# A change to a kernel

A Trainium2 kernel in raw Bass for eight cores. Each change is traced through the code before it is run; then its result is given, and at the end why.

## The inputs

From the reference program:

~~~python
kernel_name = 'mk_seq_preln_d1_jaxref_1024_c8040d'
def setup_inputs(seed: int = 0):
    np.random.seed(seed)
    _w = jnp.asarray
    def _L0_attn_setup():
        import jax, jax.numpy as jnp
        import numpy as np
        HEAD = 8
        BLOCK = 64
        D_MODEL = 1024
        key = jax.random.key(seed)
        ks = jax.random.split(key, 9)
        d = D_MODEL
        s = 0.02
        return {'src': jax.random.normal(ks[0], (4, 4096, d), dtype=jnp.float32), 'Wq': jax.random.normal(ks[1], (d, d), dtype=jnp.float32) * s, 'bq': jax.random.normal(ks[2], (d,), dtype=jnp.float32) * s, 'Wk': jax.random.normal(ks[3], (d, d), dtype=jnp.float32) * s, 'bk': jax.random.normal(ks[4], (d,), dtype=jnp.float32) * s, 'Wv': jax.random.normal(ks[5], (d, d), dtype=jnp.float32) * s, 'bv': jax.random.normal(ks[6], (d,), dtype=jnp.float32) * s, 'Wo': jax.random.normal(ks[7], (d, d), dtype=jnp.float32) * s, 'bo': jax.random.normal(ks[8], (d,), dtype=jnp.float32) * s}
    _L0_attn_in = _L0_attn_setup()
    def _L0_ffn_setup():
        import jax, jax.numpy as jnp
        import numpy as np
        import math
        BETA = 0.9
        THRESHOLD = 1.0
        NUM_STEPS = 5
        ALPHA = 2.0
        @jax.custom_vjp
        def spike_fn(u):
            return (u > 0).astype(u.dtype)
        def _spike_fwd(u):
            return (spike_fn(u), u)
        def _spike_bwd(u, g):
            s = jnp.pi / 2.0 * ALPHA * u
            return (g * (ALPHA / 2.0) / (1.0 + s * s),)
        spike_fn.defvjp(_spike_fwd, _spike_bwd)
        key = jax.random.key(seed)
        k1, k2, k3 = jax.random.split(key, 3)
        n_embd = 1024
        x = jax.random.normal(k1, (4, 2048, n_embd), dtype=jnp.float32)
        W_fc = jax.random.normal(k2, (4 * n_embd, n_embd), dtype=jnp.float32) / math.sqrt(n_embd)
        W_proj = jax.random.normal(k3, (n_embd, 4 * n_embd), dtype=jnp.float32) / math.sqrt(4 * n_embd)
        return {'x': x, 'W_fc': W_fc, 'W_proj': W_proj}
    _L0_ffn_in = _L0_ffn_setup()
    _d = {
        "L0_attn_src": _L0_attn_in["src"],
        "L0_attn_Wq": _L0_attn_in["Wq"],
        "L0_attn_bq": _L0_attn_in["bq"],
        "L0_attn_Wk": _L0_attn_in["Wk"],
        "L0_attn_bk": _L0_attn_in["bk"],
        "L0_attn_Wv": _L0_attn_in["Wv"],
        "L0_attn_bv": _L0_attn_in["bv"],
        "L0_attn_Wo": _L0_attn_in["Wo"],
        "L0_attn_bo": _L0_attn_in["bo"],
        "L0_ffn_W_fc": _L0_ffn_in["W_fc"],
        "L0_ffn_W_proj": _L0_ffn_in["W_proj"],
    }
    _x0 = _d["L0_attn_src"]
    _d["L0_attn_src"] = jax.random.normal(jax.random.fold_in(jax.random.key(seed), 1), (8, 2048, 1024), dtype=_x0.dtype)
    del _x0
    return _d
~~~

## The kernel

This version passes the check below.

~~~python
from contextlib import ExitStack
import numpy as np
import concourse.bass as bass
import concourse.mybir as mybir
from concourse.bass_utils import run_bass_kernel_spmd
F32 = mybir.dt.float32
BF16 = mybir.dt.bfloat16
ALU = mybir.AluOpType
AX = mybir.AxisListType
ACT = mybir.ActivationFunctionType
T = 2048
D = 1024
F = 4096
DKS = float(128 ** (-0.5))
EPS = 1e-5
BETA = 0.9
THRESHOLD = 1.0
NUM_STEPS = 5
def spikes(y):
    f = np.float32
    mem, total = f(0.0), 0
    for _ in range(NUM_STEPS):
        reset = f(THRESHOLD) if mem - f(THRESHOLD) > 0 else f(0.0)
        mem = f(f(f(BETA) * mem) + y) - reset
        total += bool(mem - f(THRESHOLD) > 0)
    return total
def spike_levels():
    levels = []
    for k in range(1, NUM_STEPS + 1):
        lo, hi = np.float32(0.0), np.float32(4.0)
        while np.nextafter(lo, hi) < hi:
            mid = np.float32((np.float64(lo) + np.float64(hi)) / 2)
            if spikes(mid) >= k:
                hi = mid
            else:
                lo = mid
        levels.append(float(lo))
    return levels
def qk_keys(p, heads=range(8)):
    return [(kind, p, h) for h in heads for kind in "qk"]
def v_keys(p):
    return [("v", p, tt, half) for half in range(2) for tt in range(4)]
EARLY_UP = 21
def block_keys(b):
    if b == -1:
        return qk_keys(0)
    if b == 0:
        return qk_keys(1, range(4)) + v_keys(0) + qk_keys(1, range(4, 8)) + v_keys(1)
    if b < 3:
        return qk_keys(b + 1) + v_keys(b + 1)
    return [("up", 0, fc) for fc in range(EARLY_UP)]
BY_BLOCKS = (0, 3)
FIRST_SCORES = (-1, 10)
def scores_four(b, s):
    if (b, s) == FIRST_SCORES:
        return 0, 0
    return (b, s // 8) if b >= 0 and s in (0, 8) and (b, s) != (0, 0) else None
def softmax_pair(b, s):
    slots = [0, 4, 8, 12 if b == 0 else 11]
    return slots.index(s) if b >= 0 and s in slots else None
def turn_p_pair(b, s):
    slots = [2, 6, 10, 14 if b == 0 else 13] if b in BY_BLOCKS else [5, 9, 14, 17]
    return slots.index(s) if b >= 0 and s in slots else None
def values_four(b, s):
    slots = [16, 24] if b == 0 else [14 if b in BY_BLOCKS else 13, 18]
    return slots.index(s) if b >= 0 and s in slots else None
HALVED = 3
WARM, WARM_ASK, WARM_AGAIN = 30, 7, 6
def main_order():
    keys = []
    for b in range(-1, 4):
        keys += block_keys(b)
        if b >= 0:
            keys += [("o", b, tt, half) for tt in range(4) for half in range(2)]
    keys += [("up", 0, fc) for fc in range(EARLY_UP, 32)]
    for t in range(1, 4):
        keys += [("up", t, fc) for fc in range(32)]
    return {k: n for n, k in enumerate(keys)}
LN_STATS, LN_RSTD, LN_SCALE, LN_BLOCKS = 0, 1, 2, 3
EARLY_TURNS = (8, 11, 13, 15)
def ln_unit(b, s, step):
    if b == -1:
        return 4 + EARLY_TURNS.index(s - step + 3) if s - step + 3 in EARLY_TURNS else None
    first, apart = (13, 4) if b == 0 else (3, 4)
    n, rest = divmod(s - first - step, apart)
    return 4 * (b + 2) + n if b <= 2 and rest == 0 and 0 <= n < 4 else None
def ln_turn(b, s):
    return ln_unit(b, s, 3) if b == -1 else None
BY_DMA = 8
LAST = [(2, 0, 512), (2, 512, 512), (3, 0, 512), (3, 512, 256), (3, 768, 256)]
def turn_order():
    keys = [("x", 0)]
    for b in range(-1, 4):
        for s in range(len(block_keys(b))):
            if (i := ln_turn(b, s)) is not None:
                keys.append(("x", i))
            if b not in BY_BLOCKS and (j := turn_p_pair(b, s)) is not None:
                keys.append(("pt", b, j))
    return {k: n for n, k in enumerate(keys)}
def build_nc():
    nc = bass.Bass("TRN2", target_bir_lowering=False)
    x_h = nc.dram_tensor("x", [T, D], F32, kind="ExternalInput").ap()
    wq_h = nc.dram_tensor("Wq", [8, 128, 1024], F32, kind="ExternalInput").ap()
    wk_h = nc.dram_tensor("Wk", [8, 128, 1024], F32, kind="ExternalInput").ap()
    wv_h = nc.dram_tensor("Wv", [2, 128, 4096], F32, kind="ExternalInput").ap()
    wo_h = nc.dram_tensor("Wo", [128, 8192], F32, kind="ExternalInput").ap()
    bias_h = nc.dram_tensor("bqkv", [128, 24], F32, kind="ExternalInput").ap()
    bo_h = nc.dram_tensor("bo", [D], F32, kind="ExternalInput").ap()
    w1_h = nc.dram_tensor("Wfc", [8, 128, 4096], F32, kind="ExternalInput").ap()
    w2_h = nc.dram_tensor("Wpr", [8, 128, 4096], F32, kind="ExternalInput").ap()
    out_h = nc.dram_tensor("out", [T, D], F32, kind="ExternalOutput").ap()
    x2_h = nc.dram_tensor("x2", [T, D], F32, kind="Internal").ap()
    ctx = ExitStack()
    e = ctx.enter_context
    base = (nc.sbuf_base + 63) // 64 * 64
    def at(name, offset, cols, dtype):
        return nc.alloc_sbuf_tensor_at(name, [128, cols], dtype, offset=base + offset)
    W1A, WQ, WK, WV, WO = 0, 49152, 65536, 81920, 98304
    WORK = 114688
    wq_sb = at("wq_sb", WQ, 8192, BF16)
    wk_sb = at("wk_sb", WK, 8192, BF16)
    wv_sb = at("wv_sb", WV, 8192, BF16)
    wo_sb = at("wo_sb", WO, 8192, BF16)
    xnt = [at(f"xnt_{i}", WORK + 8192 * i, 4096, BF16) for i in range(2)]
    q_sb = at("q_sb", WORK + 16384, 4096, BF16)
    k_sb = at("k_sb", WORK + 24576, 4096, BF16)
    V_AT, ATTN_AT = WORK + 32768, WORK + 40960
    v_sb = at("v_sb", V_AT, 4096, BF16)
    attn_sb = at("attn_sb", ATTN_AT, 4096, BF16)
    p_sb = [at(f"p_sb_{i}", WORK + 57344 + 1024 * i, 512, BF16) for i in range(2)]
    pt_sb = [at(f"pt_sb_{i}", WORK + a, 512, BF16) for i, a in enumerate([59392, 60416, 58368, 96256])]
    bo_sb = at("bo_sb", WORK + 61440, 1024, F32)
    h_sb = [at(f"h_sb_{i}", WORK + 1024 * i, 512, BF16) for i in range(32)]
    xn2t = at("xn2t", WORK + 49152, 4096, BF16)
    blk = [at("blk_0", W1A + 32768, 4096, BF16), at("blk_1", WORK, 4096, BF16),
           at("blk_2", WORK + 57344, 4096, BF16)]
    w1_at = [W1A + 8192 * i for i in range(6)] + [WQ, WQ + 8192]
    w2_at = [WK, WK + 8192, WV, WV + 8192, V_AT, ATTN_AT, WO, WO + 8192]
    w1_sb = [at(f"w1_sb_{i}", a, 4096, BF16) for i, a in enumerate(w1_at)]
    w2_sb = [at(f"w2_sb_{i}", a, 4096, BF16) for i, a in enumerate(w2_at)]
    xs = [at(f"xs_{i}", W1A + 32768 + 4096 * i, 1024, F32) for i in range(4)]
    xl = [at(f"xl_{i}", WORK + 65536 + 4096 * i, 1024, F32) for i in range(2)]
    xr = [at(f"xr_{i}", WORK + 73728 + 4096 * i, 1024, F32) for i in range(4)]
    xn = [at(f"xn_{i}", WORK + 90112 + 2048 * i, 1024, BF16) for i in range(2)]
    e_sb = at("e_sb", WORK + 94208, 512, F32)
    acc_sb = at("acc_sb", WORK + 94208, 1024, BF16)
    SMALL = WORK + 97280
    ident = at("ident", SMALL, 128, BF16)
    bias_sb = at("bias_sb", SMALL + 256, 24, F32)
    bqs_sb = at("bqs_sb", SMALL + 352, 8, F32)
    eps_sb = at("eps_sb", SMALL + 384, 1, F32)
    stat = [at(f"stat_{i}", SMALL + 416 + 64 * i, 12, F32) for i in range(2)]
    mv = [at(f"mv_{i}", SMALL + 544 + 32 * i, 2, F32) for i in range(2)]
    lnv = [at(f"lnv_{i}", SMALL + 608 + 32 * i, 1, F32) for i in range(2)]
    rstd = [at(f"rstd_{i}", SMALL + 672 + 32 * i, 1, F32) for i in range(2)]
    nmax = at("nmax", SMALL + 736, 8, F32)
    ssum = at("ssum", SMALL + 768, 8, F32)
    rsum = at("rsum", SMALL + 800, 8, F32)
    table_sb = at("table_sb", SMALL + 832, 1, F32)
    ps_m = [e(nc.psum_tensor(f"ps_m{i}", [128, 512], F32)) for i in range(3)]
    ps_t = e(nc.psum_tensor("ps_t", [128, 1024], BF16))
    ps_y = [e(nc.psum_tensor(f"ps_y{i}", [128, 1024], F32)) for i in range(2)]
    ps_s = ps_y[0]
    ps_v = ps_y[1]
    ps_x = [None] + [y.bitcast(BF16) for y in (ps_y[0][:, 512:1024], ps_v[:, 0:512], ps_v[:, 512:1024])]
    def sem(name):
        return e(nc.semaphore(name))
    ld_xr = [sem(f"ld_xr{i}") for i in range(4)]
    ld_xs = [sem(f"ld_xs{i}") for i in range(4)]
    ld_xl = [sem(f"ld_xl{i}") for i in range(2)]
    ld_bias, ld_bo, ld_wo = sem("ld_bias"), sem("ld_bo"), sem("ld_wo")
    ld_wq = [sem(f"ld_wq{i}") for i in range(8)]
    ld_wk = [sem(f"ld_wk{i}") for i in range(8)]
    ld_wv = [sem(f"ld_wv{i}") for i in range(2)]
    ld_w1 = [sem(f"ld_w1{i}") for i in range(8)]
    ld_w2 = [sem(f"ld_w2{i}") for i in range(8)]
    st_x2 = [sem(f"st_x2{i}") for i in range(4)]
    st_out = [sem(f"st_out{i}") for i in range(4)]
    st_last = sem("st_last")
    full_m = [sem(f"full_m{i}") for i in range(3)]
    free_m = [sem(f"free_m{i}") for i in range(3)]
    full_t, free_t = sem("full_t"), sem("free_t")
    full_x, free_x = sem("full_x"), sem("free_x")
    ve_blk = sem("ve_blk")
    ld_turn = [sem(f"ld_turn{i}") for i in range(2)]
    full_s, free_s = sem("full_s"), sem("free_s")
    full_v, free_v = sem("full_v"), sem("free_v")
    full_y, free_y = sem("full_y"), sem("free_y")
    ac_ln, ac_rstd, ac_exp = sem("ac_ln"), sem("ac_rstd"), sem("ac_exp")
    ve_var, ve_xn, ve_p, ve_sq = sem("ve_var"), sem("ve_xn"), sem("ve_p"), sem("ve_sq")
    ve_pt = sem("ve_pt")
    ve_bqs, ve_eps, ve_out = sem("ve_bqs"), sem("ve_eps"), sem("ve_out")
    ve_c = sem("ve_c")
    gp_id, ve_zero, pe_warm = sem("gp_id"), sem("ve_zero"), sem("pe_warm")
    main_no = main_order()
    turn_no = turn_order()
    levels = spike_levels()
    def bank(key):
        return ps_m[main_no[key] % 3]
    def filled(key):
        return full_m[main_no[key] % 3], main_no[key] // 3 + 1
    def emptied(key):
        return free_m[main_no[key] % 3], main_no[key] // 3 + 1
    def p_buffer(p, j):
        return p_sb[0 if p in BY_BLOCKS else j % 2]
    def pt_buffer(p, j):
        return pt_sb[j if p in BY_BLOCKS else j % 2]
    def p_turned(p, j):
        if p in BY_BLOCKS:
            return ve_pt, 4 * BY_BLOCKS.index(p) + j + 1
        return free_t, turn_no[("pt", p, j)] + 1
    def scores_at(p, bl):
        return (bl % 2, bl // 2) if p in BY_BLOCKS else (bl // 4, bl % 4)
    def values_bank(h):
        return ps_v if h % 4 < 2 else ps_s
    def last_bank(piece):
        tt, first, n = piece
        return ps_m[0][:, 0:n] if piece == LAST[-1] else ps_y[tt % 2][:, first:first + n]
    def ln_source(i):
        if i < 4:
            return xr[i], (ld_xr[i], 16)
        if i < 8:
            return xs[i - 4], (ld_xs[i - 4], 16)
        return xl[i % 2], (ld_xl[i % 2], 64 * ((i - 8) // 2 + 1))
    def turned(i):
        return (full_x, i) if 1 <= i <= 3 else (full_t, turn_no[("x", i)] + 1)
    def turned_copied(i):
        return (free_x, i) if 1 <= i <= 3 else (free_t, turn_no[("x", i)] + 1)
    def turn_bank(i):
        return ps_x[i] if 1 <= i <= 3 else ps_t[:]
    def ln_tile(n):
        return xnt[n % 2] if n < 4 else xn2t
    def tokens(turned_tile, c, first, n):
        return turned_tile[:].rearrange("p (i c t) -> p i c t", i=4, c=8)[:, first:first + n, c, :]
    def tile_turned(n):
        if n < 2:
            return turned_copied(4 * n + 3)
        return ld_turn[n % 2], 256 * (n // 2)
    def blocks_of(n):
        return blk[0 if n < 4 else 1 if n == 4 else 2]
    def tensor_program(E):
        def turn_free(key):
            if turn_no[key] > 0:
                E.wait_ge(free_t, turn_no[key])
        def turn_x(i):
            E.wait_ge(ve_xn, i + 1)
            if i == 0:
                E.wait_ge(gp_id, 2)
            if i == 0 or i > 3:
                turn_free(("x", i))
            for c in range(8):
                m = E.transpose(turn_bank(i)[:, c * 128:(c + 1) * 128],
                                xn[i % 2][:, c * 128:(c + 1) * 128], ident[:])
            m.then_inc(turned(i)[0], 1)
        def main_free(key):
            if main_no[key] >= 3:
                E.wait_ge(free_m[main_no[key] % 3], main_no[key] // 3)
        def q_or_k(key):
            kind, p, h = key
            w_sb, loaded = (wq_sb, ld_wq) if kind == "q" else (wk_sb, ld_wk)
            if h == 0 and kind == "q":
                E.wait_ge(*tile_turned(p))
            if p == 0:
                E.wait_ge(loaded[h], 16)
            main_free(key)
            for c in range(8):
                k0 = h * 1024 + c * 128
                m = E.matmul(bank(key)[:], w_sb[:, k0:k0 + 128], tokens(xnt[p % 2], c, 0, 4),
                             start=(c == 0), stop=(c == 7))
            m.then_inc(filled(key)[0], 1)
        def q_or_k_half(key, half):
            kind, _, h = key
            w_sb, loaded = (wq_sb, ld_wq) if kind == "q" else (wk_sb, ld_wk)
            if half == 0:
                E.wait_ge(loaded[h], 16)
            if key == ("q", 0, 0):
                E.wait_ge(*turned_copied(2 * half))
                E.wait_ge(*turned_copied(2 * half + 1))
            for c in range(8):
                k0 = h * 1024 + c * 128
                m = E.matmul(bank(key)[:, half * 256:(half + 1) * 256], w_sb[:, k0:k0 + 128],
                             tokens(xnt[0], c, 2 * half, 2), start=(c == 0), stop=(c == 7))
            return m
        def v_group(key):
            _, p, tt, half = key
            if p == 0:
                E.wait_ge(ld_wv[half], 16)
            main_free(key)
            for c in range(8):
                k0 = half * 4096 + c * 512
                m = E.matmul(bank(key)[:],
                             xnt[p % 2][:, tt * 1024 + c * 128:tt * 1024 + (c + 1) * 128],
                             wv_sb[:, k0:k0 + 512], start=(c == 0), stop=(c == 7))
            m.then_inc(filled(key)[0], 1)
        def o_group(key):
            _, p, tt, half = key
            if tt == 0 and half == 0:
                E.wait_ge(free_v, 8 * p + 8)
                if p == 0:
                    E.wait_ge(ld_wo, 16 * 8)
            main_free(key)
            for h in range(8):
                k0 = h * 1024 + half * 512
                m = E.matmul(bank(key)[:], attn_sb[:, h * 512 + tt * 128:h * 512 + (tt + 1) * 128],
                             wo_sb[:, k0:k0 + 512], start=(h == 0), stop=(h == 7))
            m.then_inc(filled(key)[0], 1)
        def up_group(key):
            _, t, fc = key
            if fc == 0:
                E.wait_ge(*tile_turned(4 + t))
            if t == 0 and fc % 4 == 0:
                E.wait_ge(ld_w1[fc // 4], 16 * 4)
            main_free(key)
            for c in range(8):
                k0 = (fc % 4) * 1024 + c * 128
                m = E.matmul(bank(key)[:], w1_sb[fc // 4][:, k0:k0 + 128],
                             tokens(xn2t, c, 0, 4),
                             start=(c == 0), stop=(c == 7))
            m.then_inc(filled(key)[0], 1)
        def main(key):
            if key[0] in "qk":
                q_or_k(key)
            elif key[0] == "v":
                v_group(key)
            elif key[0] == "o":
                o_group(key)
            else:
                up_group(key)
        def scores(p, f):
            if f == 0 and p > 0:
                E.wait_ge(free_v, 8 * p)
            if p + f > 0:
                E.wait_ge(free_s, 4 * p + 2 * f)
            for h in range(4 * f, 4 * f + 4):
                E.wait_ge(*emptied(("q", p, h)))
                E.wait_ge(*emptied(("k", p, h)))
                for bl in sorted(range(8), key=lambda bl: scores_at(p, bl)):
                    half, col = scores_at(p, bl)
                    s0 = (h % 4) * 256 + col * 64
                    m = E.matmul(
                        ps_s[half * 64:half * 64 + 64, s0:s0 + 64],
                        q_sb[:, h * 512 + bl * 64:h * 512 + (bl + 1) * 64],
                        k_sb[:, h * 512 + bl * 64:h * 512 + (bl + 1) * 64],
                        start=True, stop=True)
                if h % 2 == 1:
                    m.then_inc(full_s, 1)
        def turn_p(p, j):
            E.wait_ge(ve_p, 4 * p + j + 1)
            turn_free(("pt", p, j))
            for i in range(4):
                m = E.transpose(ps_t[:, i * 128:(i + 1) * 128],
                                p_buffer(p, j)[:, i * 128:(i + 1) * 128], ident[:])
            m.then_inc(full_t, 1)
        def values(p, f):
            E.wait_ge(*p_turned(p, 2 * f + 1))
            E.wait_ge(*emptied(("v", p, 3, f)))
            if p + f > 0:
                E.wait_ge(free_v, 8 * p + 4 * f)
            E.wait_ge(free_s, 4 * p + 4)
            for h in range(4 * f, 4 * f + 4):
                for bl in range(8):
                    kb = (bl % 2) * 64
                    pt = pt_buffer(p, h // 2)[kb:kb + 64, :]
                    if p in BY_BLOCKS:
                        probs = pt.rearrange("p (b g t) -> p g b t", b=2, g=8)[:, (h % 2) * 4 + bl // 2, :, :]
                    else:
                        p0 = (h % 2) * 256 + (bl % 4) // 2 * 128 + (bl // 4) * 64
                        probs = pt[:, p0:p0 + 64]
                    o0 = (bl % 2) * 512 + (h % 2) * 256 + (bl // 2) * 64
                    v0 = (bl // 2) * 1024 + h * 128
                    m = E.matmul(values_bank(h)[:, o0:o0 + 64], v_sb[kb:kb + 64, v0:v0 + 128],
                                 probs, start=True, stop=True)
                if h % 2 == 1:
                    m.then_inc(full_v, 1)
        def y_free(t, tt):
            n = 4 * t + tt
            if n < 2:
                E.wait_ge(free_v, 32)
            else:
                E.wait_ge(free_y, n - 1)
        def down_step(out, t, tt, fc, first, n):
            if tt == 0 and first == 0:
                E.wait_ge(ve_sq, 32 * t + fc + 1)
                if t == 0 and fc % 4 == 0:
                    E.wait_ge(ld_w2[fc // 4], 16 * 4 if fc < 16 else 16)
            k0 = (fc % 4) * 1024 + first
            return E.matmul(out,
                            h_sb[fc][:, tt * 128:(tt + 1) * 128],
                            w2_sb[fc // 4][:, k0:k0 + n], start=(fc == 0), stop=(fc == 31))
        E.wait_ge(ve_zero, 1)
        for i in range(WARM):
            m = E.matmul(ps_m[2][:], attn_sb[:, 0:128], attn_sb[:, 0:512], start=True, stop=True)
            if i == WARM_ASK:
                m.then_inc(pe_warm, 1)
        turn_x(0)
        turn_x(1)
        for _ in range(WARM_AGAIN):
            E.matmul(ps_m[2][:], attn_sb[:, 0:128], attn_sb[:, 0:512], start=True, stop=True)
        for s, key in enumerate(block_keys(-1)[:HALVED]):
            q_or_k_half(key, 0)
            if s < 2:
                turn_x(2 + s)
        for b in range(-1, 4):
            for s, key in enumerate(block_keys(b)):
                if (i := ln_turn(b, s)) is not None:
                    turn_x(i)
                if b not in BY_BLOCKS and (j := turn_p_pair(b, s)) is not None:
                    turn_p(b, j)
                if (which := scores_four(b, s)) is not None:
                    scores(*which)
                if (f := values_four(b, s)) is not None:
                    values(b, f)
                if b == -1 and s < HALVED:
                    q_or_k_half(key, 1).then_inc(filled(key)[0], 1)
                else:
                    main(key)
            if b >= 0:
                for tt in range(4):
                    for half in range(2):
                        main(("o", b, tt, half))
        for fc in range(EARLY_UP, 32):
            main(("up", 0, fc))
        for t in range(4):
            if t > 0:
                for fc in range(32):
                    main(("up", t, fc))
            for tt in range(4):
                y_free(t, tt)
                if t == 3 and tt >= 2:
                    for piece in (piece for piece in LAST if piece[0] == tt):
                        if piece == LAST[-1]:
                            E.wait_ge(free_m[0], sum(n % 3 == 0 for n in main_no.values()))
                        for fc in range(32):
                            m = down_step(last_bank(piece), t, tt, fc, *piece[1:])
                        m.then_inc(full_y, 1)
                    continue
                for fc in range(32):
                    for half in range(2):
                        m = down_step(ps_y[tt % 2][:, half * 512:(half + 1) * 512],
                                      t, tt, fc, half * 512, 512)
                m.then_inc(full_y, 1)
    def scalar_program(E):
        def ln_rstd(i):
            E.wait_ge(ve_var, i + 1)
            E.activation(lnv[i % 2][:], mv[i % 2][:, 1:2], ACT.Ln,
                         bias=eps_sb[:, 0:1]).then_inc(ac_ln, 1)
            E.wait_ge(ac_ln, i + 1)
            E.activation(rstd[i % 2][:], lnv[i % 2][:], ACT.Exp, scale=-0.5).then_inc(ac_rstd, 1)
        def turn_copy(i):
            E.wait_ge(*turned(i))
            E.copy(ln_tile(i // 4)[:, i % 4 * 1024:(i % 4 + 1) * 1024],
                   turn_bank(i)).then_inc(turned_copied(i)[0], 1)
        def main(key):
            E.wait_ge(*filled(key))
            if key[0] == "q":
                h = key[2]
                if key == ("q", 0, 0):
                    E.wait_ge(ve_bqs, 1)
                    E.wait_ge(ld_bias, 16)
                m = E.activation(q_sb[:, h * 512:(h + 1) * 512], bank(key)[:], ACT.Identity,
                                 bias=bqs_sb[:, h:h + 1], scale=DKS)
            elif key[0] == "k":
                h = key[2]
                m = E.activation(k_sb[:, h * 512:(h + 1) * 512], bank(key)[:], ACT.Identity,
                                 bias=bias_sb[:, 8 + h:9 + h])
            elif key[0] == "v":
                v0 = key[2] * 1024 + key[3] * 512
                m = E.copy(v_sb[:, v0:v0 + 512], bank(key)[:])
            else:
                m = E.activation(h_sb[key[2]][:], bank(key)[:], ACT.Relu)
            m.then_inc(emptied(key)[0], 1)
        def exps(p, j):
            E.wait_ge(free_s, 4 * p + j + 1)
            E.activation(e_sb[:], e_sb[:], ACT.Exp).then_inc(ac_exp, 1)
        def store_x2(p, tt):
            for half in range(2):
                E.wait_ge(*emptied(("o", p, tt, half)))
            j = 4 * p + tt
            E.dma_start(out=x2_h[j * 128:(j + 1) * 128, :], in_=xr[tt][:]).then_inc(st_x2[tt], 16)
        def value_copy(p, h):
            E.wait_ge(full_v, 4 * p + h // 2 + 1)
            src = bass.AP(values_bank(h)[:].tensor, (h % 2) * 256,
                          [[1024, 128], [512, 2], [64, 4], [1, 64]])
            dst = bass.AP(attn_sb[:].tensor, h * 512, [[4096, 128], [64, 2], [128, 4], [1, 64]])
            E.activation(dst, src, ACT.Identity,
                         bias=bias_sb[:, 16 + h:17 + h]).then_inc(free_v, 1)
        E.dma_start(out=bias_sb[:], in_=bias_h).then_inc(ld_bias, 16)
        E.wait_ge(ve_eps, 1)
        E.activation(table_sb[:], eps_sb[:], ACT.Ln)
        ln_rstd(0)
        ln_rstd(1)
        turn_copy(0)
        turn_copy(1)
        ln_rstd(2)
        ln_rstd(3)
        turn_copy(2)
        turn_copy(3)
        for b in range(-1, 4):
            for s, key in enumerate(block_keys(b)):
                if (i := ln_turn(b, s)) is not None:
                    turn_copy(i)
                if (f := values_four(b, s)) is not None:
                    value_copy(b, 4 * f)
                    value_copy(b, 4 * f + 1)
                if (i := ln_unit(b, s, LN_RSTD)) is not None:
                    ln_rstd(i)
                if b < 1 or key[0] != "v":
                    main(key)
                if f is not None:
                    value_copy(b, 4 * f + 2)
                    value_copy(b, 4 * f + 3)
                if (j := softmax_pair(b, s)) is not None:
                    exps(b, j)
            if b >= 0:
                for tt in range(4):
                    store_x2(b, tt)
        for fc in range(EARLY_UP, 32):
            main(("up", 0, fc))
        for t in range(4):
            if t > 0:
                for fc in range(32):
                    main(("up", t, fc))
            if t < 3:
                i = 20 + 4 * t
                for j in range(4):
                    ln_rstd(i + j)
    def vector_program(E):
        steps = 0
        def chained(instruction):
            nonlocal steps
            steps += 1
            instruction.then_inc(ve_c, 1)
            return steps
        def ln_stats(i):
            src, loaded = ln_source(i)
            E.wait_ge(*loaded)
            chained(E.bn_stats(stat[i % 2][:, 0:6], src[:, 0:512]))
            n = chained(E.bn_stats(stat[i % 2][:, 6:12], src[:, 512:1024]))
            E.wait_ge(ve_c, n)
            E.bn_aggr(mv[i % 2][:], stat[i % 2][:]).then_inc(ve_var, 1)
        def ln_scale(i):
            src, _ = ln_source(i)
            E.wait_ge(ac_rstd, i + 1)
            if 2 <= i < BY_DMA + 2:
                E.wait_ge(*turned(i - 2))
            elif i >= BY_DMA + 2:
                E.wait_ge(ve_blk, i - 2 - BY_DMA + 1)
            E.tensor_scalar(xn[i % 2][:], src[:], mv[i % 2][:, 0:1], rstd[i % 2][:, 0:1],
                            ALU.subtract, ALU.mult).then_inc(ve_xn, 1)
        def ln_blocks(i):
            n, u = divmod(i, 4)
            if u == 0 and n in (3, 6, 7):
                E.wait_ge(*tile_turned(n - 1))
            E.wait_ge(ve_xn, i + 1)
            dst = blocks_of(n)[:].rearrange("p (a c u t) -> p c a u t", a=4, c=8, u=4)
            E.transpose(dst[:, :, :, u, :],
                        xn[i % 2][:].rearrange("p (c a t) -> p c a t", c=8, a=4)).then_inc(ve_blk, 1)
        def softmax_shift(p, j):
            s8 = ps_s[:, j % 2 * 512:(j % 2 + 1) * 512].rearrange("p (g k) -> p g k", g=8)
            E.wait_ge(full_s, 4 * p + j + 1)
            c = chained(E.tensor_reduce(nmax[:], s8, AX.X, ALU.max, negate=True))
            E.wait_ge(ve_c, c)
            E.tensor_tensor(e_sb[:].rearrange("p (g k) -> p g k", g=8), s8,
                            nmax[:].unsqueeze(2).broadcast_to([128, 8, 64]),
                            ALU.add).then_inc(free_s, 1)
        def softmax_scale(p, j):
            e8 = e_sb[:].rearrange("p (g k) -> p g k", g=8)
            E.wait_ge(ac_exp, 4 * p + j + 1)
            c = chained(E.tensor_reduce(ssum[:], e8, AX.X, ALU.add))
            E.wait_ge(ve_c, c)
            c = chained(E.reciprocal(rsum[:], ssum[:]))
            E.wait_ge(ve_c, c)
            if p in BY_BLOCKS and j > 0:
                E.wait_ge(*p_turned(p, j - 1))
            if p == 1 and j == 1:
                E.wait_ge(full_v, 4)
            E.tensor_tensor(p_buffer(p, j)[:].rearrange("p (g k) -> p g k", g=8), e8,
                            rsum[:].unsqueeze(2).broadcast_to([128, 8, 64]),
                            ALU.mult).then_inc(ve_p, 1)
        def p_turn(p, j):
            blocks = p_buffer(p, j)[:].rearrange("p (g b t) -> p g b t", g=8, b=2)
            turned = pt_buffer(p, j)[:].rearrange("p (b g t) -> p g b t", b=2, g=8)
            if p > 0:
                E.wait_ge(full_v, 4 * p)
            E.wait_ge(ve_p, 4 * p + j + 1)
            c = chained(E.transpose(turned, blocks))
            E.wait_ge(ve_c, c)
            for r in range(4):
                half, to = r % 2, r // 2 * 2 + 1 - r % 2
                m = E.transpose(turned[32 * to:32 * to + 32, :, half, :],
                                blocks[32 * r:32 * r + 32, :, 1 - half, :])
            m.then_inc(ve_pt, 1)
        def p_copy(p, j):
            E.wait_ge(full_t, turn_no[("pt", p, j)] + 1)
            E.tensor_copy(pt_buffer(p, j)[:], ps_t[:, 0:512]).then_inc(free_t, 1)
        def v_copy(key):
            _, p, tt, half = key
            E.wait_ge(*filled(key))
            v0 = tt * 1024 + half * 512
            E.tensor_copy(v_sb[:, v0:v0 + 512], bank(key)[:]).then_inc(emptied(key)[0], 1)
        def add_bo(p, tt):
            E.wait_ge(ld_xr[tt], 16 * (p + 1))
            if p == 0 and tt == 0:
                E.wait_ge(ld_bo, 16)
            return chained(E.tensor_tensor(xr[tt][:], xr[tt][:], bo_sb[:], ALU.add))
        def o_add(p, tt, added):
            E.wait_ge(ve_c, added)
            for half in range(2):
                key = ("o", p, tt, half)
                hs = slice(half * 512, (half + 1) * 512)
                E.wait_ge(*filled(key))
                E.tensor_tensor(xr[tt][:, hs], bank(key)[:], xr[tt][:, hs],
                                ALU.add).then_inc(emptied(key)[0], 1)
        def square(t, fc):
            E.wait_ge(*emptied(("up", t, fc)))
            E.tensor_tensor(h_sb[fc][:], h_sb[fc][:], h_sb[fc][:], ALU.mult).then_inc(ve_sq, 1)
        def spike_count(y, acc, x, before, last):
            if before > 0:
                E.wait_ge(ve_out, before)
            c = chained(E.tensor_single_scalar(acc, y, levels[0], ALU.is_gt))
            for level in levels[1:]:
                E.wait_ge(ve_c, c)
                m = E.scalar_tensor_tensor(acc, y, level, acc, ALU.is_gt, ALU.add)
                if level != levels[-1]:
                    c = chained(m)
            m.then_inc(free_y, 1)
            E.wait_ge(free_y, last)
            E.scalar_tensor_tensor(x, acc, 1.0 / NUM_STEPS, x, ALU.mult,
                                   ALU.add).then_inc(ve_out, 1)
        def outputs(t, tt):
            n = 4 * t + tt
            E.wait_ge(full_y, n + 1)
            E.wait_ge(ld_xr[tt], 16 * (5 + t))
            spike_count(ps_y[tt % 2][:], acc_sb[:], xr[tt][:], n, n + 1)
        E.memset(eps_sb[:], EPS).then_inc(ve_eps, 1)
        E.memset(attn_sb[:, 0:512], 0.0).then_inc(ve_zero, 1)
        ln_stats(0)
        ln_stats(1)
        ln_scale(0)
        ln_scale(1)
        ln_stats(2)
        ln_stats(3)
        ln_scale(2)
        ln_scale(3)
        E.wait_ge(ld_bias, 16)
        E.tensor_single_scalar(bqs_sb[:], bias_sb[:, 0:8], DKS, ALU.mult).then_inc(ve_bqs, 1)
        for b in range(-1, 4):
            keys = block_keys(b)
            added = {}
            for s, key in enumerate(keys):
                if (j := softmax_pair(b, s)) is not None:
                    softmax_shift(b, j)
                if (j := turn_p_pair(b, s)) is not None:
                    if b in BY_BLOCKS:
                        p_turn(b, j)
                    else:
                        p_copy(b, j)
                if (i := ln_unit(b, s, LN_SCALE)) is not None:
                    ln_scale(i)
                if b >= 0 and (i := ln_unit(b, s, LN_BLOCKS)) is not None:
                    ln_blocks(i)
                if (i := ln_unit(b, s, LN_STATS)) is not None:
                    ln_stats(i)
                if s > 0 and (j := softmax_pair(b, s - 1)) is not None:
                    softmax_scale(b, j)
                if b > 0 and key[0] == "v":
                    v_copy(key)
                if b == 3 and s > 0:
                    square(0, s - 1)
                if b >= 0 and s >= len(keys) - 4:
                    tt = s - (len(keys) - 4)
                    added[tt] = add_bo(b, tt)
            if b == 3:
                square(0, EARLY_UP - 1)
            if b >= 0:
                for tt in range(4):
                    o_add(b, tt, added[tt])
        for fc in range(EARLY_UP, 32):
            square(0, fc)
        for t in range(4):
            if t > 0:
                outputs(t - 1, 3)
                for fc in range(32):
                    square(t, fc)
            if t < 3:
                i = 20 + 4 * t
                ln_stats(i)
                ln_stats(i + 1)
                for j in (i, i + 1):
                    ln_scale(j)
                    ln_blocks(j)
                ln_stats(i + 2)
                outputs(t, 0)
                ln_scale(i + 2)
                ln_blocks(i + 2)
                ln_stats(i + 3)
                ln_scale(i + 3)
                ln_blocks(i + 3)
            else:
                outputs(t, 0)
            outputs(t, 1)
            if t < 3:
                outputs(t, 2)
        for n, (tt, first, cols) in enumerate(LAST):
            cs = slice(first, first + cols)
            E.wait_ge(full_y, 15 + n)
            E.wait_ge(ld_xr[tt], 16 * 8)
            spike_count(last_bank((tt, first, cols)), acc_sb[:, cs], xr[tt][:, cs],
                        max(14, 13 + n if n < 4 else 16), 15 + n)
    def gpsimd_program(E):
        def w_load(dst, src, done):
            E.dma_start(out=dst, in_=src).then_inc(done, 16)
        def store_out(t, tt):
            j = 4 * t + tt
            E.wait_ge(ve_out, j + 1)
            E.dma_start(out=out_h[j * 128:(j + 1) * 128, :], in_=xr[tt][:]).then_inc(st_out[tt], 16)
        def w_pieces(dst, src, done):
            for j in range(src.shape[1] // 1024):
                w_load(dst[:, j * 1024:(j + 1) * 1024], src[:, j * 1024:(j + 1) * 1024], done)
        def w1_load(i):
            w_pieces(w1_sb[i], w1_h[i], ld_w1[i])
        def w2_load(i):
            if i < 4:
                w_pieces(w2_sb[i], w2_h[i], ld_w2[i])
            else:
                w_load(w2_sb[i][:], w2_h[i], ld_w2[i])
        E.iota(ident[:], [[1, 128]], base=0, channel_multiplier=-1,
               allow_small_or_imprecise_dtypes=True).then_inc(gp_id, 1)
        E.wait_ge(gp_id, 1)
        E.tensor_single_scalar(ident[:], ident[:], 0.0, ALU.is_equal).then_inc(gp_id, 1)
        E.wait_ge(pe_warm, 1)
        for h in range(8):
            hs = slice(h * 1024, (h + 1) * 1024)
            if h >= 2:
                E.wait_ge(ld_wq[h - 2], 16)
            w_load(wq_sb[:, hs], wq_h[h], ld_wq[h])
            if h >= 2:
                E.wait_ge(ld_wk[h - 2], 16)
            w_load(wk_sb[:, hs], wk_h[h], ld_wk[h])
        for half in range(2):
            E.wait_ge(ld_wk[6 + half], 16)
            w_load(wv_sb[:, half * 4096:(half + 1) * 4096], wv_h[half], ld_wv[half])
        E.wait_ge(*filled(("v", 0, 0, 0)))
        w_pieces(wo_sb, wo_h, ld_wo)
        E.wait_ge(*filled(("q", 1, 4)))
        w1_load(0)
        E.wait_ge(*filled(("v", 1, 0, 0)))
        w1_load(1)
        E.wait_ge(*filled(("q", 2, 0)))
        w1_load(5)
        E.wait_ge(*filled(("q", 2, 4)))
        w1_load(2)
        E.wait_ge(*filled(("v", 2, 0, 0)))
        w1_load(3)
        E.wait_ge(*tile_turned(3))
        w1_load(4)
        E.wait_ge(*filled(("q", 3, 7)))
        w1_load(6)
        w1_load(7)
        E.wait_ge(*filled(("k", 3, 7)))
        w2_load(0)
        w2_load(1)
        E.wait_ge(*filled(("v", 3, 3, 1)))
        w2_load(2)
        w2_load(3)
        E.wait_ge(full_v, 16)
        w2_load(4)
        E.wait_ge(*filled(("o", 3, 3, 1)))
        w2_load(5)
        w2_load(6)
        w2_load(7)
        for t in range(3):
            for tt in range(4):
                store_out(t, tt)
    def sync_program(E):
        def rows(src, j):
            return src[j * 128:(j + 1) * 128, :]
        def xl_load(i):
            n, u = divmod(i, 4)
            if i >= 10:
                E.wait_ge(ve_xn, i - 1)
            src = (x_h if n < 4 else x2_h)[n % 4 * 512:(n % 4 + 1) * 512, :]
            if n >= 4:
                for tt in range(4):
                    E.wait_ge(st_x2[tt], 16 * (n - 3))
            for g in range(4):
                r = 128 * g + 32 * u
                E.dma_start(out=xl[i % 2][32 * g:32 * g + 32, :],
                            in_=src[r:r + 32, :]).then_inc(ld_xl[i % 2], 16)
        def xr_load(k, tt):
            src = rows(x_h, 4 * k + tt) if k < 4 else rows(x2_h, 4 * (k - 4) + tt)
            if 0 < k < 5:
                E.wait_ge(st_x2[tt], 16 * k)
            elif k > 4:
                E.wait_ge(st_out[tt], 16 * (k - 4))
            E.dma_start(out=xr[tt][:], in_=src).then_inc(ld_xr[tt], 16)
        def turn_tile(n):
            E.wait_ge(ve_blk, 4 * n + 4 - BY_DMA)
            if n < 4:
                E.wait_ge(*filled(("v", n - 2, 3, 1)))
            elif n > 4:
                E.wait_ge(*filled(("up", n - 5, 31)))
            dst = ln_tile(n)
            for i in range(4):
                for a in range(4):
                    E.dma_start(out=dst[32 * a:32 * a + 32, i * 1024:(i + 1) * 1024],
                                in_=blocks_of(n)[32 * i:32 * i + 32, a * 1024:(a + 1) * 1024]
                                ).then_inc(ld_turn[n % 2], 16)
        for tt in range(4):
            xr_load(0, tt)
        for i in range(4):
            E.wait_ge(ld_wk[i + 1], 16)
            E.dma_start(out=xs[i][:], in_=rows(x_h, 4 + i)).then_inc(ld_xs[i], 16)
        E.wait_ge(ld_wv[1], 16)
        E.dma_start(out=bo_sb[:], in_=bass.AP(bo_h.tensor, 0, [[0, 128], [1, 1024]])).then_inc(ld_bo, 16)
        xl_load(8)
        xl_load(9)
        for b in range(3):
            for i in (4 * b + 10, 4 * b + 11):
                xl_load(i)
            if b > 0:
                for tt in range(4):
                    xr_load(b, tt)
            for i in (4 * b + 12, 4 * b + 13):
                xl_load(i)
            turn_tile(b + 2)
        for tt in range(4):
            xr_load(3, tt)
        xl_load(22)
        xr_load(4, 0)
        E.wait_ge(ld_w2[7], 16)
        for tt in range(1, 4):
            xr_load(4, tt)
        xl_load(23)
        turn_tile(5)
        for t in range(1, 4):
            if t < 3:
                for i in (4 * t + 20, 4 * t + 21):
                    xl_load(i)
            for tt in range(4):
                xr_load(4 + t, tt)
            if t < 3:
                for i in (4 * t + 22, 4 * t + 23):
                    xl_load(i)
                turn_tile(5 + t)
        for tt in range(2):
            E.wait_ge(ve_out, 13 + tt)
            E.dma_start(out=rows(out_h, 12 + tt), in_=xr[tt][:]).then_inc(st_last, 16)
        for n, (tt, first, cols) in enumerate(LAST):
            cs = slice(first, first + cols)
            E.wait_ge(ve_out, 15 + n)
            E.dma_start(out=rows(out_h, 12 + tt)[:, cs], in_=xr[tt][:, cs]).then_inc(st_last, 16)
        for tt in range(4):
            E.wait_ge(st_out[tt], 16 * 3)
        E.wait_ge(st_last, 16 * 7)
    with nc.Block() as block:
        @block.tensor
        def _(E):
            tensor_program(E)
        @block.vector
        def _(E):
            vector_program(E)
        @block.scalar
        def _(E):
            scalar_program(E)
        @block.gpsimd
        def _(E):
            gpsimd_program(E)
        @block.sync
        def _(E):
            sync_program(E)
    ctx.close()
    return nc
_NC_CACHE = None
def get_nc():
    global _NC_CACHE
    if _NC_CACHE is None:
        _NC_CACHE = build_nc()
    return _NC_CACHE
def kernel(L0_attn_src, L0_attn_Wq, L0_attn_bq, L0_attn_Wk, L0_attn_bk,
           L0_attn_Wv, L0_attn_bv, L0_attn_Wo, L0_attn_bo,
           L0_ffn_W_fc, L0_ffn_W_proj):
    nc = get_nc()
    def f32(a):
        return np.asarray(a, dtype=np.float32)
    def whole(a):
        return np.ascontiguousarray(a)
    x = f32(L0_attn_src)
    def by_head(w):
        return whole(f32(w).reshape(8, 128, 8, 128).transpose(2, 1, 0, 3).reshape(8, 128, 1024))
    wv = f32(L0_attn_Wv).reshape(8, 128, 2, 512).transpose(2, 1, 0, 3).reshape(2, 128, 4096)
    wo = f32(L0_attn_Wo).reshape(8, 128, 1024).transpose(1, 0, 2).reshape(128, 8192)
    bias = np.stack([f32(b).reshape(8, 128) for b in (L0_attn_bq, L0_attn_bk, L0_attn_bv)])
    w1 = f32(L0_ffn_W_fc).reshape(8, 4, 128, 8, 128).transpose(0, 4, 1, 3, 2).reshape(8, 128, 4096)
    w2 = f32(L0_ffn_W_proj).reshape(1024, 8, 4, 128).transpose(1, 3, 2, 0).reshape(8, 128, 4096)
    common = {
        "Wq": by_head(L0_attn_Wq),
        "Wk": by_head(L0_attn_Wk),
        "Wv": whole(wv),
        "Wo": whole(wo),
        "bqkv": whole(bias.transpose(2, 0, 1).reshape(128, 24)),
        "bo": whole(f32(L0_attn_bo)),
        "Wfc": whole(w1),
        "Wpr": whole(w2),
    }
    in_maps = [dict(common, x=whole(x[c])) for c in range(8)]
    res = run_bass_kernel_spmd(nc, in_maps, core_ids=list(range(8)))
    return np.stack([res.results[c]["out"] for c in range(8)], axis=0)
~~~

## The check

Each version is built for the chip and then run in the instruction-level simulator with its race detector on. The run must end, and the outputs must be finite and agree with the reference within bounds. A version can fail by a data race, a semaphore race, a deadlock, NaN or inf, wrong values, a read of memory that it has not written, or a refusal by the build. The simulator fills memory that was never written with NaN and refuses most reads of bytes that still belong to an earlier tile.

## Change 1, to the kernel above

~~~diff
--- before.py
+++ after.py
@@ -88,6 +88,7 @@
     return ln_unit(b, s, 3) if b == -1 else None
 BY_DMA = 8
 LAST = [(2, 0, 512), (2, 512, 512), (3, 0, 512), (3, 512, 256), (3, 768, 256)]
+BY_GPSIMD = (2,)
 def turn_order():
     keys = [("x", 0)]
     for b in range(-1, 4):
@@ -188,10 +189,10 @@
     full_y, free_y = sem("full_y"), sem("free_y")
     ac_ln, ac_rstd, ac_exp = sem("ac_ln"), sem("ac_rstd"), sem("ac_exp")
     ve_var, ve_xn, ve_p, ve_sq = sem("ve_var"), sem("ve_xn"), sem("ve_p"), sem("ve_sq")
-    ve_pt = sem("ve_pt")
+    ve_pt, gp_out = sem("ve_pt"), sem("gp_out")
     ve_bqs, ve_eps, ve_out = sem("ve_bqs"), sem("ve_eps"), sem("ve_out")
     ve_c = sem("ve_c")
-    gp_id, ve_zero, pe_warm = sem("gp_id"), sem("ve_zero"), sem("pe_warm")
+    gp_done, ve_zero, pe_warm = sem("gp_done"), sem("ve_zero"), sem("pe_warm")
     main_no = main_order()
     turn_no = turn_order()
     levels = spike_levels()
@@ -245,7 +246,7 @@
         def turn_x(i):
             E.wait_ge(ve_xn, i + 1)
             if i == 0:
-                E.wait_ge(gp_id, 2)
+                E.wait_ge(gp_done, 2)
             if i == 0 or i > 3:
                 turn_free(("x", i))
             for c in range(8):
@@ -614,7 +615,7 @@
         def square(t, fc):
             E.wait_ge(*emptied(("up", t, fc)))
             E.tensor_tensor(h_sb[fc][:], h_sb[fc][:], h_sb[fc][:], ALU.mult).then_inc(ve_sq, 1)
-        def spike_count(y, acc, x, before, last):
+        def spike_count(y, acc, x, before, last, add=True):
             if before > 0:
                 E.wait_ge(ve_out, before)
             c = chained(E.tensor_single_scalar(acc, y, levels[0], ALU.is_gt))
@@ -624,6 +625,8 @@
                 if level != levels[-1]:
                     c = chained(m)
             m.then_inc(free_y, 1)
+            if not add:
+                return
             E.wait_ge(free_y, last)
             E.scalar_tensor_tensor(x, acc, 1.0 / NUM_STEPS, x, ALU.mult,
                                    ALU.add).then_inc(ve_out, 1)
@@ -706,7 +709,7 @@
             E.wait_ge(full_y, 15 + n)
             E.wait_ge(ld_xr[tt], 16 * 8)
             spike_count(last_bank((tt, first, cols)), acc_sb[:, cs], xr[tt][:, cs],
-                        max(14, 13 + n if n < 4 else 16), 15 + n)
+                        max(14, 13 + n if n < 4 else 16), 15 + n, n not in BY_GPSIMD)
     def gpsimd_program(E):
         def w_load(dst, src, done):
             E.dma_start(out=dst, in_=src).then_inc(done, 16)
@@ -725,9 +728,9 @@
             else:
                 w_load(w2_sb[i][:], w2_h[i], ld_w2[i])
         E.iota(ident[:], [[1, 128]], base=0, channel_multiplier=-1,
-               allow_small_or_imprecise_dtypes=True).then_inc(gp_id, 1)
-        E.wait_ge(gp_id, 1)
-        E.tensor_single_scalar(ident[:], ident[:], 0.0, ALU.is_equal).then_inc(gp_id, 1)
+               allow_small_or_imprecise_dtypes=True).then_inc(gp_done, 1)
+        E.wait_ge(gp_done, 1)
+        E.tensor_single_scalar(ident[:], ident[:], 0.0, ALU.is_equal).then_inc(gp_done, 1)
         E.wait_ge(pe_warm, 1)
         for h in range(8):
             hs = slice(h * 1024, (h + 1) * 1024)
@@ -772,6 +775,14 @@
         for t in range(3):
             for tt in range(4):
                 store_out(t, tt)
+        for n in BY_GPSIMD:
+            tt, first, cols = LAST[n]
+            cs = slice(first, first + cols)
+            E.wait_ge(ld_xr[tt], 16 * 8)
+            E.wait_ge(free_y, 15 + n)
+            E.tensor_single_scalar(xl[0][:, 0:cols], acc_sb[:, cs], 1.0 / NUM_STEPS, ALU.mult).then_inc(gp_done, 1)
+            E.wait_ge(gp_done, 3)
+            E.tensor_tensor(xr[tt][:, cs], xl[0][:, 0:cols], xr[tt][:, cs], ALU.add).then_inc(gp_out, 1)
     def sync_program(E):
         def rows(src, j):
             return src[j * 128:(j + 1) * 128, :]
@@ -848,7 +859,10 @@
             E.dma_start(out=rows(out_h, 12 + tt), in_=xr[tt][:]).then_inc(st_last, 16)
         for n, (tt, first, cols) in enumerate(LAST):
             cs = slice(first, first + cols)
-            E.wait_ge(ve_out, 15 + n)
+            if n in BY_GPSIMD:
+                E.wait_ge(gp_out, BY_GPSIMD.index(n) + 1)
+            else:
+                E.wait_ge(ve_out, 15 + n if n < 2 else 15 + n - len(BY_GPSIMD))
             E.dma_start(out=rows(out_h, 12 + tt)[:, cs], in_=xr[tt][:, cs]).then_inc(st_last, 16)
         for tt in range(4):
             E.wait_ge(st_out[tt], 16 * 3)
~~~

### Trace

1. The hunks in order.
 - `BY_GPSIMD = (2,)` selects piece 2 of `LAST`, which is (3, 0, 512).
 - A semaphore `gp_out` is added, and `gp_id` becomes `gp_done`.
 - The tensor engine's wait in `turn_x` is renamed.
 - `spike_count` gains `add=True`. With False it returns after the `free_y` increment, so there is no `wait_ge(free_y, last)` and no final add with its `ve_out` increment.
 - The last vector loop passes `n not in BY_GPSIMD`.
 - The GpSimd identity setup uses the renamed semaphore.
 - The GpSimd tail gets two instructions. One goes from `acc_sb` to `xl[0]`, the other adds `xl[0]` into `xr[3]`.
 - Sync waits on `gp_out` for piece 2, and on shifted `ve_out` counts for later pieces.

2. Names and semaphore supply. `gp_id` was used in `turn_x`, the iota, the GpSimd wait and the compare, and each use is renamed. Semaphore total: loads 47, stores 9, full_m/free_m 6, t and x pairs 4, `ve_blk` 1, `ld_turn` 2, s, v and y pairs 6, ac 3, the ve group of four, `ve_pt` and `gp_out` 2, `ve_bqs`/`ve_eps`/`ve_out` 3, `ve_c` 1, and the last three. That is 91, below the 256 on the core, of which some are reserved. No new memory is allocated.

3. `gp_done` values. Iota gives 1, the compare gives 2, and the new multiply gives 3. Tensor waits for 2 at `turn_x(0)`. Could the increment to 3 stand in for 2? It is issued behind `wait_ge(free_y, 17)`, which needs the last matmuls, and those follow `turn_x(0)` on the tensor queue. GpSimd's own `wait_ge(gp_done, 3)` is met only by the multiply. Both waits have a single meaning.

4. `ve_out` values. The `outputs` calls are t=0..2 with four each and t=3 with tt=0,1, so 14 increments. In the last loop n=0 gives 15, n=1 gives 16, n=2 gives none, n=3 gives 17 and n=4 gives 18. Sync waits: n=0 for 15, n=1 for 16, n=2 for `gp_out` at `index(2)+1` = 1, n=3 for 15+3-1 = 17, n=4 for 18. Each matches its own piece's increment. The earlier waits, 13 and 14 in sync and at most 12 in `store_out`, fall before the missing increment.

5. Does a vector wait still count on the lost increment? `before` is `max(14, 13 + n if n < 4 else 16)`, so 14, 14, 15, 16, 16 for n=0..4. At n=3 the count is already 16 from n=1, and at n=4 it is 16 or 17. No wait asks for 17 on the vector engine, so nothing blocks.

6. Are those waits still enough for `acc_sb`? Piece 2 writes columns 0:512, last read by piece 0's final add (15). It waits for 15. Piece 3 writes 512:768, last read by piece 1 (16), and waits for 16. Piece 4 writes 768:1024, also read by piece 1, and waits for 16. GpSimd reads 0:512 while pieces 3 and 4 write 512 and up. No later code writes 0:512, and `e_sb`, which aliases it, ended with the attention blocks. The unordered interval touches disjoint bytes.

7. `free_y` values. Fourteen `outputs` give 14, and n=0..4 give 15..19. The increment stays on `m`, ahead of `if not add: return`. GpSimd waits `15 + n` = 17, reached by piece 2's last level instruction. Could an increment of piece 3 arrive first? All increments come from the vector engine, whose queue the Trainium skill calls strict FIFO. Piece 3's level chain also starts after piece 2's levels in that queue. A completed `m` means the five-level chain is final, since each level waits on `ve_c` for the previous one. Vector waits of 18 and 19 for n=3 and 4 stay reachable. Tensor's `y_free` asks at most `free_y` 14, unchanged.

8. Does dropping `wait_ge(free_y, 17)` leave a hazard between piece 2 and piece 3 on the vector engine? Piece 3's first instruction reads `ps_y[1]` columns 512:768 and writes `acc_sb[:, 512:768]`. It reads nothing that piece 2's `m` writes. Its first chained increment has number c, and the next level waits for c. The `ve_c` numbering counts the same `chained` calls as before, because the final add was never chained. No dependence was carried by the removed wait.

9. `xl[0]` as scratch. It occupies WORK+65536..69632. `blk_2` ends at 57344+8192 = 65536 and `bo_sb` at 61440+4096 = 65536, while `xl[1]` starts at 69632. Nothing overlaps it. Who touches it last? The `xl_load` calls go up to i=31, and `xl[0]` takes even i, ending with 30. `ln_stats(30)` waits `ld_xl[0]` for 64*12 = 768, which is all 12 even loads of 4 DMAs at 16, so no DMA is left in flight. Its bn_stats reads finish before `wait_ge(ve_c, n)`. `ln_scale(30)` reads it and increments `ve_xn`, and `ln_blocks(30)` waits `ve_xn` 31 on the same engine. The t=2 pass then ends well before `free_y` 17. So the GpSimd write is ordered after every old access through `E.wait_ge(free_y, 15 + n)`.

10. `xr[3]`. `xr_load(7, 3)` is the eighth load, since k=0..7, so `ld_xr[3]` ends at 128 = 16*8. GpSimd waits for exactly that. That load waited `st_out[3]` 48, so store (2,3) has finished reading. GpSimd reads and writes columns 0:512. Vector pieces 3 and 4 touch 512:768 and 768:1024, and their stores slice the same columns. Piece 2's vector part receives `x` but returns before using it. Only GpSimd writes 0:512, and the store waits on `gp_out`.

11. GpSimd pair. The multiply writes `xl[0][:, 0:512]` and the add reads it after `wait_ge(gp_done, 3)`. The Trainium skill's GPSIMD page warns that consecutive Pool instructions do not form a barrier, and this wait on the producer's completion supplies one.
 - Are the operands legal? `acc_sb`, `xl` and `xr` are all in SBUF, and the PSUM reads of `last_bank` stay on the vector engine, so the ban on GpSimd with PSUM is respected.
 - Shapes are [128,512] each, bf16 to fp32 and then fp32 add.
 - `tensor_single_scalar` is already issued on this engine for `ident`, here with `mult`.
 - The port shared with the vector engine costs only blocking time.

12. Values and termination. `acc` holds integers 0..5, exact in bf16. Multiplying by 0.2 in fp32 and then adding x gives the earlier formula up to rounding. GpSimd reaches the tail after `store_out(2,3)`, which needs `ve_out` 12. It then needs `free_y` 17, which depends on nothing that comes after this wait on GpSimd. Sync blocks at piece 2 until `gp_out` 1, and neither vector nor GpSimd waits for sync's later stores. `st_last` totals 2+5 = 7 DMAs, matching `16 * 7`. There is no cycle.

13. Weighing. Counts, slices and reuse all close. The riskiest new access is the GpSimd write to `xl[0]` with the read of `acc_sb[:, 0:512]`. It is closed by `E.wait_ge(free_y, 15 + n)`, together with the earlier vector waits on `ld_xl` and `ve_xn`. The remaining doubt is a strict view by the detector or builder of the mixed-dtype GpSimd operation. The forecast is a pass.

Verdict before the run: it passes the check (chance of passing: 94 in 100).

### Result

The version passed the check.

## Why change 1 passed

A near version was refused by the build:

~~~text
ValueError: I-6569: Engine Pool is invalid for TensorScalarPtr instruction. Must be DVE. A scalar_tensor_tensor runs only on the Vector engine (DVE), and the compiler refuses the program. Use nc.vector.scalar_tensor_tensor
  line 891, in get_nc: _NC_CACHE = build_nc()
  line 879, in build_nc: @block.gpsimd
  line 881, in _: gpsimd_program(E)
  line 783, in gpsimd_program: E.scalar_tensor_tensor(xr[tt][:, cs], acc_sb[:, cs], 1.0 / NUM_STEPS, xr[tt][:, cs], ALU.mult,
~~~

From that version to this one:

~~~diff
--- before.py
+++ after.py
@@ -89,5 +89,5 @@
 BY_DMA = 8
 LAST = [(2, 0, 512), (2, 512, 512), (3, 0, 512), (3, 512, 256), (3, 768, 256)]
-BY_GPSIMD = (2, 3)
+BY_GPSIMD = (2,)
 def turn_order():
     keys = [("x", 0)]
@@ -193,5 +193,5 @@
     ve_bqs, ve_eps, ve_out = sem("ve_bqs"), sem("ve_eps"), sem("ve_out")
     ve_c = sem("ve_c")
-    gp_id, ve_zero, pe_warm = sem("gp_id"), sem("ve_zero"), sem("pe_warm")
+    gp_done, ve_zero, pe_warm = sem("gp_done"), sem("ve_zero"), sem("pe_warm")
     main_no = main_order()
     turn_no = turn_order()
@@ -247,5 +247,5 @@
             E.wait_ge(ve_xn, i + 1)
             if i == 0:
-                E.wait_ge(gp_id, 2)
+                E.wait_ge(gp_done, 2)
             if i == 0 or i > 3:
                 turn_free(("x", i))
@@ -729,7 +729,7 @@
                 w_load(w2_sb[i][:], w2_h[i], ld_w2[i])
         E.iota(ident[:], [[1, 128]], base=0, channel_multiplier=-1,
-               allow_small_or_imprecise_dtypes=True).then_inc(gp_id, 1)
-        E.wait_ge(gp_id, 1)
-        E.tensor_single_scalar(ident[:], ident[:], 0.0, ALU.is_equal).then_inc(gp_id, 1)
+               allow_small_or_imprecise_dtypes=True).then_inc(gp_done, 1)
+        E.wait_ge(gp_done, 1)
+        E.tensor_single_scalar(ident[:], ident[:], 0.0, ALU.is_equal).then_inc(gp_done, 1)
         E.wait_ge(pe_warm, 1)
         for h in range(8):
@@ -781,6 +781,7 @@
             E.wait_ge(ld_xr[tt], 16 * 8)
             E.wait_ge(free_y, 15 + n)
-            E.scalar_tensor_tensor(xr[tt][:, cs], acc_sb[:, cs], 1.0 / NUM_STEPS, xr[tt][:, cs], ALU.mult,
-                                   ALU.add).then_inc(gp_out, 1)
+            E.tensor_single_scalar(xl[0][:, 0:cols], acc_sb[:, cs], 1.0 / NUM_STEPS, ALU.mult).then_inc(gp_done, 1)
+            E.wait_ge(gp_done, 3)
+            E.tensor_tensor(xr[tt][:, cs], xl[0][:, 0:cols], xr[tt][:, cs], ALU.add).then_inc(gp_out, 1)
     def sync_program(E):
         def rows(src, j):
~~~

The easiest break was operand and instruction legality on Pool for piece 2 of `LAST`. The near version issued `E.scalar_tensor_tensor(xr[tt][:, cs], acc_sb[:, cs], 1.0 / NUM_STEPS, ...)` on GpSimd. The build answered `Engine Pool is invalid for TensorScalarPtr instruction. Must be DVE`. The rule comes from that message.

This version splits it into `E.tensor_single_scalar(xl[0][:, 0:cols], ...)`, a form that the kernel already issues on this engine for `ident`, and `E.tensor_tensor(...)`, which the GPSIMD page describes as a Pool instruction. All operands are in SBUF.

The split adds a dependence through `xl[0]`, and `E.wait_ge(gp_done, 3)` orders it: iota gives 1, the compare 2, the multiply 3. The GPSIMD page requires such a wait only where a different core wrote the partitions. Whether the pair would pass without it was not run.

`E.wait_ge(free_y, 15 + n)`, 17 for n = 2, puts the pair after the finished counts in `acc_sb`. It also follows the last use of `xl[0]`, load 30. Later vector pieces write columns 512 and up. Sync waits on `gp_out` 1 for piece 2, then `ve_out` 17 and 18, which are the values left once piece 2 no longer increments it.

On a chip. No chip run of this version is shown, and a pass in the simulator leaves that open.

The trace in hindsight. The forecast was right. Step 11 decided it: it checked that the operands of both Pool instructions are in SBUF, pointed to the existing `tensor_single_scalar` on `ident`, and named the wait between the pair. It gave no ground for Pool accepting `tensor_tensor`; the GPSIMD page supplies that. Steps 4 to 7 closed the shifted counts and step 9 the reuse of `xl[0]`. Recounted: 91 semaphores; `before` values 14, 14, 15, 16, 16; 768 for `ld_xl[0]`; 128 for `ld_xr[3]`; seven `st_last` DMAs. The pass settles step 13's doubt about how the builder and detector take the mixed-dtype GpSimd operation. No step rested on left-out lines.

To carry over. When work moves from the Vector engine to GpSimd, check each instruction kind against what Pool accepts, since `scalar_tensor_tensor` is refused there. If it is split in two, check the scratch buffer's last user and the semaphore count between the halves.
